# A change to a kernel

A Trainium2 kernel in raw Bass. Each change is traced through the code before it is run; then its result is given, and at the end why.

## The inputs

From the reference program:

~~~python
kernel_name = 'mk_prb_d1_jaxref_r4_a749c7'
~~~

The reference program's inputs, by name, type and shape:

~~~text
L0_attn_x: float32 [8, 512, 256]
L0_attn_Wq: float32 [256, 1024]
L0_attn_Wk: float32 [256, 1024]
L0_attn_Wv: float32 [256, 1024]
L0_attn_proj: float32 [64, 64]
L0_attn_Wo: float32 [1024, 256]
L0_attn_bo: float32 [256]
L0_ffn_g1: float32 [256]
L0_ffn_g2: float32 [256]
L0_ffn_wq: float32 [256, 256]
L0_ffn_wk: float32 [256, 64]
L0_ffn_wv: float32 [256, 64]
L0_ffn_wo: float32 [256, 256]
L0_ffn_gate: float32 [256, 4]
L0_ffn_w1: float32 [4, 256, 768]
L0_ffn_w2: float32 [4, 768, 256]
L0_ffn_w3: float32 [4, 256, 768]
~~~

## The kernel

This version passes the check below. Parts that the changes do not touch are left out, as marked.

~~~python
from contextlib import ExitStack
import concourse.bass as bass
from concourse import mybir
F32 = mybir.dt.float32
F32R = mybir.dt.float32r
BF16 = mybir.dt.bfloat16
ALU = mybir.AluOpType
ACT = mybir.ActivationFunctionType
AX = mybir.AxisListType.X
P = 128
B, S, D = 8, 512, 256
NJ = S // P
KT = D // P
# ... lines 14 to 16 left out
NH, NKV, HD = 16, 4, 16
NU = NH // 2
# ... lines 19 to 25 left out
NP_ = LH // 2
PW = 2 * LD + 1
CT = 32
NE, HID = 4, 768
NM = HID // P
class Steps:
    def __init__(self, sem, per):
        self.sem, self.per, self.b, self.k = sem, per, 0, 0
    def start(self, b):
        self.b, self.k = b, 0
    def link(self, eng, ins):
        self.k += 1
        assert self.k <= self.per, "more steps than counted"
        ins.then_inc(self.sem, 1)
        eng.wait_ge(self.sem, self.b * self.per + self.k)
    def end(self):
        assert self.k == self.per, (self.k, self.per)
def first(b):
    return isinstance(b, int) and b == 0
def mm3(nc, out, lh, ll, rh, rl, start, stop):
# ... lines 46 to 52 stand in the diff
    with ExitStack() as ctx:
        def sb(name, shape, dt=F32):
# ... lines 55 to 61 stand in the diff
        cos = sb("cos", [P, S])
        sin = sb("sin", [P, S])
        g1c = sb("g1c", [P, KT])
        WQ, WK, WV = 2 * D, 4 * 64, NKV * HD
        wA = [sb(f"wA{i}", [P, KT, WQ + WK + WV], F32R) for i in range(2)]
        wO = [sb(f"wO{i}", [P, KT, D], F32R) for i in range(2)]
        zrow = sb("zrow", [2, 1, S])
# ... lines 69 to 75 left out
        mhalf = sb("mhalf", [P, 2 * NJ])
        xr = sb("xr", [P, NJ, D])
        xrT = [sb(f"xrT{i}", [P, KT, S], F32R) for i in range(2)]
        rc = sb("rc", [P, 3, S])
        rs = sb("rs", [P, 3, S])
        raw = rc[:, 0:KT, :]
        mask = rs[:, 0, 0:P]
        qk = sb("qk", [P, 2, 3, S], F32R)
        qs = [sb(f"qs{i}", [P, NU, S], F32R) for i in range(2)]
        kp = [sb(f"kp{i}", [P, 2, NKV, S], F32R) for i in range(2)]
        v32 = [sb(f"v32{i}", [P, NJ, NKV, 32]) for i in range(2)]
        vnew = sb("vnew", [P, NJ, NKV, HD])
        negm = sb("negm", [P, NJ, P])
# ... lines 89 to 92 left out
        on2 = sb("on2", [P, NJ, D])
        o2T = [sb(f"o2T{i}", [P, KT, S], F32R) for i in range(2)]
        y2 = sb("y2", [P, NJ, D])
        ones = y2[0:1, 0:2, :].rearrange("p j d -> p (j d)").unsqueeze(1)
        ps = ctx.enter_context(nc.psum_tensor("ps", [P, 8, 512], F32))
# ... lines 98 to 104 stand in the diff
        ones_loaded = [sem(f"ones_loaded{i}") for i in range(2)]
        mask_turned = sem("mask_turned")
# ... lines 107 to 110 left out
        ln_steps = Steps(sem("ln_step"), 7)
        front_psum = sem("front_psum")
        front_evac = sem("front_evac")
        front_hi = sem("front_hi")
        parts_ready = sem("parts_ready")
        parts_steps = Steps(sem("parts_step"), 6)
        parts_stored = sem("parts_stored")
# ... lines 118 to 120 left out
        v_ready = sem("v_ready")
# ... lines 122 to 134 left out
        y2_stored = sem("y2_stored")
        NF, NM_, NX, NT = 9, 6 * NU, 5 * NU, 4
# ... lines 137 to 142 stand in the diff
        def order(f, m, e, t):
            E = [("exp", u, k) for u in range(NU) for k in range(5)] if e is not None else []
            out, ready = [], []
            rows_at = (9, 10) if e is not None else (6, 7)
            front_at = [rows_at[1] + 2 + (7 * n // 2 if e is not None else 3 * n) + k for n in range(NF) for k in range(2)]
# ... lines 148 to 179 left out
            if e is not None:
                out += quad(NQ - 1)
# ... lines 182 to 187 stand in the diff
            if f is not None and e is None:
                sp.wait_ge(zeros_ready, 2 - par)
                for a in range(2):
# ... lines 191 to 204 stand in the diff
                    r = 64 * a + SHIFT_ROW
                    sp.dma_start(qs[par][r:r + 1, :, :].bitcast(F32),
                                 negT[NU * a:NU * a + NU, :].bitcast(F32)).then_inc(shift_loaded, 16)
            if f is not None:
                load_stacks(sp, f, e, par, 1)
        def load_stacks(sp, f, e, par, half):
            q, k = qs[1 - par][:].bitcast(F32), kp[1 - par][:].bitcast(F32)
# ... lines 212 to 219 stand in the diff
                for r, h in PARTS_Q:
                    src = qk_d[h, 0:NH * HD, :].rearrange("(u a c) t -> a c u t", a=2, c=HD)
                    sp.dma_start(q[64 * a + r:64 * a + r + HD, us, :], src[a][:, us, :]).then_inc(stacked[half], 16)
                for r, h in PARTS_K:
                    src = qk_d[h, NH * HD:(NH + NKV) * HD, :].rearrange("(g c) t -> c g t", c=HD)
                    sp.dma_start(k[64 * a + r:64 * a + r + HD, a, gs, :], src[:, gs, :]).then_inc(stacked[half], 16)
# ... lines 226 to 234 stand in the diff
                        if not first(m):
                            pe.wait_ge(shift_evac, m)
                        pe.wait_ge(front_evac, NF * f)
                    if n < KT:
                        pe.wait_ge(xr_ready, NJ * f + NJ)
# ... lines 240 to 246 stand in the diff
                    else:
                        for j in (2 * k, 2 * k + 1):
                            for kt in range(KT):
                                l = [xrT[i][:, kt, j * P:(j + 1) * P] for i in range(2)]
                                w = [wA[i][:, kt, WQ + WK:] for i in range(2)]
# ... lines 252 to 255 left out
                elif what == "max":
                    j, heads = MUNITS[k]
                    i = 6 * n + k
                    if i == 0 and isinstance(m, int) and m < 2:
                        pe.wait_ge(ones_loaded[par], 32)
# ... lines 261 to 271 left out
                elif what == "shift":
                    pe.wait_ge(front_evac, NF * ((f if f is not None else B - 1) + 1))
# ... lines 274 to 279 left out
                elif what == "exp":
# ... lines 281 to 286 left out
                    at = 0
# ... lines 288 to 320 left out
                elif what == "tail":
# ... lines 322 to 330 left out
                    else:
                        j = 2 * (n - KT) + k
                        for kt in range(KT):
                            l = [o2T[h][:, kt, j * P:(j + 1) * P] for h in range(2)]
                            last = mm3(nc, ps[:, TAILB, k * D:(k + 1) * D], l[0], l[1],
                                       wO[0][:, kt, :], wO[1][:, kt, :], kt == 0, kt == KT - 1)
                    if k:
                        last.then_inc(tail_psum, 1)
        def act_part(act, f, m, e, t, par):
# ... lines 340 to 346 stand in the diff
                    q = n // 2
# ... lines 348 to 350 left out
                    bank = ps[:, banks[i % len(banks)], :]
# ... lines 352 to 357 left out
                    nc.scalar.activation(o, w, ACT.Exp, scale=HD ** -0.5).then_inc(exp_done, 1)
                elif what == "pv" and k == len(PV_PIECES) - 1:
# ... lines 360 to 362 left out
                    nc.scalar.copy(oT[:, n % 2, :], ps[:, PVB, :]).then_inc(pv_evac, 1)
                elif what == "tail" and n < KT and k:
                    act.wait_ge(tail_psum, NT * t + n + 1)
                    nc.scalar.copy(o2T[0][:, n, :], ps[:, TAILB, :]).then_inc(tail_hi, 1)
        def dve_part(dve, f, m, e, t, par):
            if m is not None:
                if not (isinstance(m, int) and m < 2):
                    dve.wait_ge(pv_done, NQ * (m - 1))
# ... lines 371 to 377 stand in the diff
                        dve.wait_ge(x_loaded, 16 * (f + 1))
                    for j in (2 * k, 2 * k + 1):
                        last = nc.vector.bn_stats(st[:, j, :], x_sb[:, j, :])
                    ln_steps.link(dve, last)
# ... lines 382 to 391 left out
                elif what == "rows":
                    if k == 0:
                        dve.wait_ge(roots_ready, f + 1)
                        ln_steps.link(dve, nc.vector.tensor_tensor(sc[:], inv[:, 0, :], inv[:, 1, :], ALU.mult))
                        ln_steps.end()
# ... lines 397 to 411 stand in the diff
                    else:
                        dve.wait_ge(front_psum, NF * f + n + 1)
                        nc.vector.tensor_copy(vnew[:], bank[:, 0:NJ * WV].rearrange("p (j g c) -> p j g c", j=NJ, c=HD)
                                              ).then_inc(front_evac, 1)
                elif what == "max":
# ... lines 417 to 420 left out
                    src = ps[:, MAXB + i % 3, 0:w * len(heads)].rearrange("p (a k) -> p a k", k=w)
                    if len(heads) == 2:
                        dst = negm[:, j, n:n + NU + 1:NU]
                    else:
                        dst = negm[:, j, heads[0] * NU + n:heads[0] * NU + n + 1]
                    nc.vector.tensor_reduce(dst, src, AX, ALU.max, negate=True).then_inc(max_evac, 1)
                elif what == "shift":
# ... lines 428 to 430 left out
                    nc.vector.tensor_copy(negT[:], ps[0:NH, FRONT, :]).then_inc(shift_evac, 1)
                elif what == "ot":
                    dve.wait_ge(ot_psum, NQ * e + n + 1)
                    o = ps[:, TAILB, :].rearrange("p (j s c) -> p j s c", j=NJ, s=4)
                    nc.vector.reciprocal(rsum[:], o[:, :, :, HD]).then_inc(ot_recip, 1)
                    dve.wait_ge(ot_recip, NQ * e + n + 1)
                    nc.vector.tensor_tensor(on2[:, :, n * 64:(n + 1) * 64].rearrange("p j (s c) -> p j s c", s=4),
                                            o[:, :, :, 0:HD], rsum[:].unsqueeze(3).broadcast_to([P, NJ, 4, HD]),
                                            ALU.mult).then_inc(ot_evac, 1)
                elif what == "tail" and k:
                    if n < KT:
                        dve.wait_ge(tail_hi, KT * t + n + 1)
                        nc.vector.tensor_tensor(o2T[1][:, n, :], ps[:, TAILB, :], o2T[0][:, n, :].bitcast(F32),
                                                ALU.subtract).then_inc(tail_evac, 1)
# ... lines 445 to 450 left out
                                              ps[:, TAILB, :].rearrange("p (j d) -> p j d", j=2)).then_inc(tail_evac, 1)
# ... lines 452 to 457 stand in the diff
            if not first(f):
                pool.wait_ge(xr_ready, NJ * f)
                pool.dma_start(x_sb[:], x_v[f]).then_inc(x_loaded, 16)
            pool.wait_ge(stats_ready, f + 1)
# ... lines 462 to 472 stand in the diff
                nc.gpsimd.tensor_tensor(qk[:, 1, T, :], rc[:, T, :], qk[:, 0, T, :].bitcast(F32),
                                        ALU.subtract).then_inc(parts_ready, 1)
# ... lines 475 to 489 left out
        def _(sp):
            sp.dma_start(ident[:], ident_d).then_inc(consts_loaded, 16)
            sp.dma_start(mask, mask_d).then_inc(consts_loaded, 16)
            sp.dma_start(cos[:], cos_d).then_inc(consts_loaded, 16)
            sp.dma_start(sin[:], sin_d).then_inc(consts_loaded, 16)
            sp.dma_start(g1c[:], g1.rearrange("(k p) -> p k", p=P), allow_slow_non_contiguous=True).then_inc(consts_loaded, 16)
            sp.dma_start(raw[:, :, 0:D], wq.rearrange("(k p) n -> p k n", p=P)).then_inc(weights_loaded, 16)
            sp.dma_start(raw[:, :, D:D + WV], wk.rearrange("(k p) n -> p k n", p=P)).then_inc(weights_loaded, 16)
            sp.dma_start(raw[:, :, D + WV:D + 2 * WV], wv.rearrange("(k p) n -> p k n", p=P)).then_inc(weights_loaded, 16)
            sp.dma_start(on2[:, 0:KT, :], wo.rearrange("(k p) n -> p k n", p=P)).then_inc(weights_loaded, 16)
            load_ahead(sp)
            program(sp, sync_part)
            sp.wait_ge(y2_stored, 16 * B)
        @block.tensor
# ... lines 504 to 571 stand in the diff
    with ExitStack() as ctx:
        def sb(name, shape, dt=F32):
# ... lines 574 to 581 stand in the diff
        WO = [sb(f"WO{i}", [P, NP_, D], F32R) for i in range(2)]
# ... lines 583 to 589 left out
        r1 = sb("r1", [P, NJ, D])
# ... lines 591 to 601 left out
        rdT = sb("rdT", [P, S], F32R)
        NQR = 4
        kvf = qs[:, 0:2, :].rearrange("p a (q c) -> p (a q) c", c=P)
        rd, rh = qs[:, 3, :], qs[:, 2, :].bitcast(F32R)
        QS = [sb(f"QS{i}", [P, NP_, S], F32R) for i in range(2)]
# ... lines 607 to 617 stand in the diff
        hi_made = sem("w_hi_made")
# ... lines 619 to 621 left out
        zeros_ready = sem("zeros2_ready")
# ... lines 623 to 631 left out
        ln_steps = Steps(sem("ln2_step"), 2)
# ... lines 633 to 704 left out
        def pe_part(pe, b, n):
            pe.wait_ge(ring_evac_dve, NRD * b + KT)
            for u in range(16):
                j, w, half = u // 4, (WK, WK, WV, WV)[u % 4], u % 2
# ... lines 709 to 744 left out
            for p in range(NP_):
                bank, at = NUM[p]
# ... lines 747 to 867 left out
        def dve_part(dve, b, n):
# ... lines 869 to 893 left out
            def kw(i):
                dve.wait_ge(kw_hi, NKW * b + i + 1)
                nc.vector.tensor_tensor(KW[1][:, 2 * i:2 * i + 2, :], ps[:, DB + i % 2, :].rearrange("p (a d) -> p a d", a=2),
                                        KW[0][:, 2 * i:2 * i + 2, :].bitcast(F32), ALU.subtract).then_inc(kw_lo, 1)
# ... lines 898 to 910 left out
            for a in range(2):
                dve.wait_ge(kv_hi, 2 * b + a + 1)
                nc.vector.tensor_tensor(diagonal(KV[1], a), diagonal(kvt, a), diagonal(KV[0], a).bitcast(F32),
                                        ALU.subtract).then_inc(kv_lo, 1)
# ... lines 915 to 923 left out
        def dve_rdt(dve, e):
            dve.wait_ge(rd_hi, e + 1)
            nc.vector.scalar_tensor_tensor(out=rdT[:], in0=rh.bitcast(F32), scalar=lowm[:, 0:1], in1=rd,
                                           op0=ALU.mult, op1=ALU.add).then_inc(rdt_ready, 1)
        def dve_finish(dve, e):
# ... lines 929 to 932 left out
            for p in range(NP_ // 2, NP_):
                dve.wait_ge(qs_hi, NP_ * e + p + 1)
                nc.vector.tensor_tensor(QS[1][:, p, :], qs[:, p % NQR, :], QS[0][:, p, :].bitcast(F32),
                                        ALU.subtract).then_inc(qs_lo, 1)
            for i in range(2):
                dve_z(dve, e, i)
        def pool_norm(pool, n):
            pool.wait_ge(stats_ready, n + 1)
            nc.gpsimd.tensor_tensor(inv[:], vin[:], mhalf[:], ALU.pow).then_inc(roots_ready, 1)
# ... lines 942 to 958 left out
        def pool_low(pool, e, n):
            for p in range(n):
                pool.wait_ge(qs_hi, NP_ * e + p + 1)
                nc.gpsimd.tensor_tensor(QS[1][:, p, :], qs[:, p % NQR, :], QS[0][:, p, :].bitcast(F32),
                                        ALU.subtract).then_inc(qs_lo, 1)
        def sync_load(sp, n):
            if not first(n):
                sp.wait_ge(r1_stored, 16 * n)
            sp.dma_start(r1[:], y2_v[n]).then_inc(y2_loaded, 16)
        def sync_part(sp, b, n):
            sp.wait_ge(r1_ready, b + 1)
            sp.dma_start(r1_v[b], r1[:]).then_inc(r1_stored, 16)
# ... lines 971 to 983 left out
            part(eng, B - 1, None)
# ... lines 985 to 994 stand in the diff
            sp.dma_start(qf[:, 4:7, :].rearrange("p a n -> p (a n)")[:, 0:NP_ * P + 1], sel_d).then_inc(sel_loaded, 16)
            sync_load(sp, 0)
            sp.dma_start(bob[:], bo.rearrange("(a d) -> a d", a=1).broadcast_to([P, D])).then_inc(bob_loaded, 16)
            program(sp, sync_part)
            sync_z(sp, B - 1)
            sp.wait_ge(z_stored, 16 * B)
# ... lines 1001 to 1012 stand in the diff
                        last = nc.tensor.transpose(ps[:, c // 512, c % 512:c % 512 + P],
                                                   (wq_raw, kf)[i][:, kt, p * P:(p + 1) * P], ident[:])
# ... lines 1015 to 1027 left out
            pe.wait_ge(zeros_ready, 3)
# ... lines 1029 to 1033 left out
        def _(act):
            for i, w in enumerate((WQ, WK)):
# ... lines 1036 to 1038 left out
                nc.scalar.copy(qf[:, 0:4, :], ps[:, 0:4, :]).then_inc(turned_copied, 1)
# ... lines 1040 to 1043 left out
                if i == 0:
                    act.wait_ge(wv_loaded, 16)
                    nc.scalar.copy(WV[0][:], va_k).then_inc(hi_made, 1)
            act_turn(act, 0)
            act.wait_ge(wo_loaded, 16)
            nc.scalar.copy(WO[0][:], wo_raw).then_inc(wo_hi_made, 1)
            act.wait_ge(lo_made, 2)
            act.wait_ge(pool_lo_made, 2)
            act.wait_ge(zeros_ready, 3)
            program(act, act_part)
# ... lines 1054 to 1060 stand in the diff
            pool_norm(pool, 0)
            pool.wait_ge(hi_made, KT + 1)
            nc.gpsimd.tensor_tensor(WV[1][:], va_k, WV[0][:].bitcast(F32), ALU.subtract).then_inc(pool_lo_made, 1)
            pool.wait_ge(wo_hi_made, 1)
            nc.gpsimd.tensor_tensor(WO[1][:], wo_raw, WO[0][:].bitcast(F32), ALU.subtract).then_inc(pool_lo_made, 1)
# ... lines 1066 to 1071 left out
        def _(dve):
            nc.vector.memset(epsb[:], LIN_EPS)
            nc.vector.memset(hm[:], 0.0).then_inc(zeros_ready, 1)
            dve.wait_ge(zeros_ready, 1)
# ... lines 1076 to 1078 left out
            last.then_inc(zeros_ready, 1)
            dve.wait_ge(zeros_ready, 2)
# ... lines 1081 to 1088 left out
            nc.vector.tensor_copy(SEL[:].rearrange("p q c -> p (q c)"), qf[:, 4:6, :].rearrange("p a n -> p (a n)")
                                  ).then_inc(zeros_ready, 1)
            dve.wait_ge(zeros_ready, 3)
            for i, w in enumerate((WQ, WK)):
                for kt in range(KT):
                    dve.wait_ge(hi_made, (KT + 1) * i + kt + 1)
                    last = nc.vector.tensor_tensor(w[1][:, kt, :].rearrange("p (b n) -> p b n", b=2),
                                                   ps[:, 4 + 2 * kt:6 + 2 * kt, :],
                                                   w[0][:, kt, :].rearrange("p (b n) -> p b n", b=2).bitcast(F32),
                                                   ALU.subtract)
                last.then_inc(lo_made, 1)
            dve_turn(dve, 0)
# ... lines 1101 to 1107 stand in the diff
    with ExitStack() as ctx:
        def sb(name, shape, dt=F32):
# ... lines 1110 to 1116 stand in the diff
        W1, W3 = ([sb(f"{n}{i}", [P, NE, KT, HID], F32R) for i in range(2)] for n in ("W1_", "W3_"))
        W2 = [sb(f"W2_{i}", [P, NE, NM, D], F32R) for i in range(2)]
# ... lines 1119 to 1130 stand in the diff
        ms = sb("ms", [P, NJ])
        inv = sb("inv3", [P, NJ])
        xfT = [sb(f"xfT{i}", [P, KT, S], F32R) for i in range(2)]
        NHR = 3
        hT = [sb(f"hT{i}", [P, NHR, S], F32R) for i in range(2)]
# ... lines 1136 to 1143 left out
        ps = ctx.enter_context(nc.psum_tensor("ps3", [P, 8, 512], F32))
        YB = 4
        consts_loaded = sem("consts3_loaded")
        w_loaded = [sem(f"w3_loaded{i}") for i in range(NST)]
        hi_steps = Steps(sem("w3_hi"), 3 * NE)
        w_split = sem("w3_split")
        gate_steps0 = Steps(sem("gate_prep"), 2)
        zeros_ready = sem("zeros3_ready")
        r1_loaded = sem("r1_loaded")
        z_loaded = sem("z_loaded")
        n_steps = Steps(sem("norm3_step"), 3)
# ... lines 1155 to 1162 left out
        gate_steps = Steps(sem("gate_step"), 10)
# ... lines 1164 to 1228 left out
        def act_turn(act, n):
            for kt in range(KT):
                act.wait_ge(xt_psum, KT * n + kt + 1)
                nc.scalar.copy(xfT[0][:, kt, :], ps[:, kt, :]).then_inc(xt_hi, 1)
# ... lines 1233 to 1280 left out
        def dve_gate(dve, n):
# ... lines 1282 to 1307 left out
            nc.vector.tensor_tensor(comb[:], comb[:], wide(lsum[:]), ALU.mult).then_inc(comb_ready, 1)
            s.end()
        comb_ready = sem("comb_ready")
        def dve_part(dve, b, n):
# ... lines 1312 to 1322 left out
            for i in range(NH_):
# ... lines 1324 to 1328 left out
                nc.vector.tensor_tensor(h32[:, i % 2, :], sl[:, i % 2, :], ps[:, 2 * (i % 2) + 1, :],
                                        ALU.mult).then_inc(h_ready, 1)
# ... lines 1331 to 1341 left out
        def pool_norm(pool, n):
            pool.wait_ge(ms_ready, n + 1)
            nc.gpsimd.tensor_tensor(inv[:], ms[:], mhalf[:], ALU.pow).then_inc(roots_ready, 1)
        def pool_part(pool, b, n):
            if n is not None:
                pool_load(pool, n)
            for i in range(NH_):
                pool.wait_ge(h_hi, NH_ * b + i + 1)
                nc.gpsimd.tensor_tensor(hT[1][:, i % NHR, :], h32[:, i % 2, :], hT[0][:, i % NHR, :].bitcast(F32),
                                        ALU.subtract).then_inc(h_lo, 1)
# ... lines 1352 to 1355 left out
        def pool_acc(pool, n):
            pool.wait_ge(z_loaded, 16 * (n + 1))
            pool.wait_ge(r1_loaded, 16 * (n + 1))
            nc.gpsimd.tensor_tensor(acc, acc, r1, ALU.add).then_inc(acc_ready, 1)
        def pool_load(pool, n):
# ... lines 1361 to 1363 left out
            pool.dma_start(r1, r1_v[n]).then_inc(r1_loaded, 16)
        def sync_part(sp, b, n):
            sp.wait_ge(y_evac, NE * (b + 1))
            sp.dma_start(out_v[b], acc).then_inc(out_stored, 16)
            sp.wait_ge(out_stored, 16 * (b + 1))
            if n is not None:
                sp.dma_start(acc, z_v[n]).then_inc(z_loaded, 16)
# ... lines 1371 to 1384 left out
        def dve_split(dve, i):
            e, k = CH[i]
            dve.wait_ge(w_loaded[i % NST], 16 * (i // NST + 1))
            if k < 2:
                w = (W1, W3)[k]
                src = staged[:, i % NST, :].rearrange("p (k n) -> p k n", n=HID)
# ... lines 1391 to 1397 left out
            else:
                src = staged[:, i % NST, :].rearrange("p (k n) -> p k n", n=D)
                hi_steps.link(dve, nc.vector.tensor_copy(W2[0][:, e, :, :], src))
                last = nc.vector.tensor_tensor(W2[1][:, e, :, :], src, W2[0][:, e, :, :].bitcast(F32), ALU.subtract)
            last.then_inc(w_split, 1)
# ... lines 1403 to 1409 stand in the diff
            sync_weights(sp, range(len(CH)))
# ... lines 1411 to 1417 stand in the diff
        @block.scalar
# ... lines 1419 to 1423 left out
        def _(pool):
            nc.gpsimd.memset(mhalf[:], -0.5).then_inc(zeros_ready, 1)
            pool.wait_ge(zeros_ready, 1)
# ... lines 1427 to 1429 left out
            program(pool, pool_part)
# ... lines 1431 to 1437 stand in the diff
            for kt in range(KT):
                last = nc.vector.scalar_tensor_tensor(out=G[1][:, kt, :], in0=graw[:, kt, :], scalar=g2c[:, kt:kt + 1],
                                                      in1=G[0][:, kt, :].bitcast(F32), op0=ALU.mult, op1=ALU.subtract)
            gate_steps0.link(dve, last)
# ... lines 1442 to 1448 left out
_INS = ['L0_attn_x', 'L0_attn_Wq', 'L0_attn_Wk', 'L0_attn_Wv', 'L0_attn_proj', 'L0_attn_Wo', 'L0_attn_bo',
        'L0_ffn_g1', 'L0_ffn_g2', 'L0_ffn_wq', 'L0_ffn_wk', 'L0_ffn_wv', 'L0_ffn_wo', 'L0_ffn_gate',
        'L0_ffn_w1', 'L0_ffn_w2', 'L0_ffn_w3']
def build(nc, t, out):
    qk_d = nc.dram_tensor("qk_scratch", (2, 3 * P, S), F32).ap()
    y2_d = nc.dram_tensor("y2_scratch", (B, S, D), F32).ap()
# ... lines 1455 to 1471 stand in the diff
    sel = np.zeros((P, NP_ * P + 1), dtype=np.float32)
    for p in range(NP_):
        for a in range(2):
            r, c = CT * (p % 4) + 2 * (p // 4) + a, p * P + a * LD
            sel[[r, r + CT // 2], c:c + LD] = 1.0
# ... lines 1477 to 1500 left out
~~~

## The check

Each version is built for the chip and then run in the instruction-level simulator with its race detector on. The run must end, and the outputs must be finite and agree with the reference within bounds. A version can fail by a data race, a semaphore race, a deadlock, NaN or inf, wrong values, a read of memory that it has not written, or a refusal by the build. The simulator fills memory that was never written with NaN and refuses most reads of bytes that still belong to an earlier tile. The race detector takes semaphore waits and drains, with what follows from them, as order. Queue order serves between TensorE's matmuls and transposes, except in the row-tile case below; on another engine it does not order a compute instruction's write after an earlier compute instruction's read, whatever the distance. It also counts as data races, when nothing orders them, two engines on one PSUM bank and 32-partition quadrant, reads included; two matmuls from different row tiles of one tiling mode into one bank and quadrant; and two Pool instructions in which different Q7 cores both read or both write the same 16 partitions, the cores being counted from each operand's start partition. A wait on an engine's compute instruction covers its earlier compute instructions. Most reads of SBUF or PSUM bytes last written under another tensor's name are refused, padding included.

## Change 1, to the kernel above

~~~diff
--- before.py
+++ after.py
@@ -46,7 +46,7 @@
     nc.tensor.matmul(out, lh, rh, start=start, stop=False)
     nc.tensor.matmul(out, lh, rl, start=False, stop=False)
     return nc.tensor.matmul(out, ll, rh, start=False, stop=stop)
-def softmax_attention(nc, x, g1, wq, wk, wv, wo, ident_d, mask_d, cos_d, sin_d, qk_d, y2_d, load_ahead):
+def softmax_attention(nc, x, g1, wq, wk, wv, wo, ident_d, mask_d, cos_d, sin_d, qk_d, y2_d, ident, load_ahead, zero_ahead):
     x_v = x.rearrange("b (j p) d -> b p j d", p=P)
     y2_v = y2_d.rearrange("b (j p) d -> b p j d", p=P)
     qk_v = qk_d.rearrange("h (T p) t -> p T h t", p=P)
@@ -55,7 +55,6 @@
             return ctx.enter_context(nc.sbuf_tensor(name, shape, dt))
         def sem(name):
             return ctx.enter_context(nc.semaphore(name))
-        ident = sb("ident", [P, P])
         identb = sb("identb", [P, P], BF16)
         maskM = sb("maskM", [P, P], BF16)
         maskE = sb("maskE", [P, P], BF16)
@@ -98,7 +97,7 @@
         FRONT, MAXB, EXPB, PVB, TAILB = 0, 1, 4, 6, 7
         consts_loaded = sem("consts_loaded")
         weights_loaded = sem("weights_loaded")
-        pool_prep = Steps(sem("pool_prep_step"), 1)
+        pool_prep = Steps(sem("pool_prep_step"), 2)
         dve_prep = Steps(sem("dve_prep_step"), 2)
         weights_ready = sem("weights_ready")
         zeros_ready = sem("zeros_ready")
@@ -137,6 +136,7 @@
         STACKS = 1 + 2 * 3 + 2 * 3
         MUNITS = [(3, (0,)), (3, (1,)), (2, (0,)), (2, (1,)), (1, (0, 1)), (0, (0, 1))]
         XUNITS = [[(0, 0)], [(0, 1), (0, 3)], [(1, 0)], [(1, 1), (1, 3)], [(0, 2), (1, 2)]]
+        T_ORDER = (2, 0, 1)
         STATS_AT, EXP_FROM = (0, 1, 3), 6
         TAIL_AT = [4, 5, 7, 8, 10, 11, 13, 14]
         PV_PIECES = ((0,), (1,), (2, 3))
@@ -182,6 +182,8 @@
             if m is not None:
                 out.insert(len(out) - 3 if e is not None else len(out), ("shift", 0, 0))
             return out
+        def front_bank(e, n):
+            return ps[:, FRONT if e is not None or n % 2 == 0 else EXPB, :]
         def exp_banks(m):
             return (EXPB, EXPB + 1) if m is not None else (EXPB, EXPB + 1, MAXB, MAXB + 1, MAXB + 2)
         def sync_part(sp, f, m, e, t, par):
@@ -191,14 +193,14 @@
                     r = 64 * a + SHIFT_ROW
                     sp.dma_start(kp[1 - par][r:r + 1, a, :, :].bitcast(F32), ones.broadcast_to([1, NKV, S])).then_inc(ones_loaded[1 - par], 16)
             if f is not None:
-                for T in range(3):
-                    sp.wait_ge(parts_ready, 3 * f + 1 + T)
+                for i, T in enumerate(T_ORDER):
+                    sp.wait_ge(parts_ready, 3 * f + 1 + i)
                     sp.dma_start(qk_v[:, T, :, :], qk[:, :, T, :].bitcast(F32)).then_inc(parts_stored, 16)
+                    if i == 1:
+                        load_stacks(sp, f, e, par, 0)
             if t is not None:
                 sp.wait_ge(tail_evac, NT * t + NT)
                 sp.dma_start(y2_v[t], y2[:]).then_inc(y2_stored, 16)
-            if f is not None:
-                load_stacks(sp, f, e, par, 0)
             if m is not None:
                 sp.wait_ge(shift_evac, m + 1)
                 for a in range(2):
@@ -212,8 +214,7 @@
             us, gs = slice(4 * half, 4 * half + 4), slice(2 * half, 2 * half + 2)
             if e is not None:
                 sp.wait_ge(exp_psum, NX * e + NX // 2 * (half + 1))
-            if half == 0:
-                sp.wait_ge(parts_stored, 16 * 3 * (f + 1))
+            sp.wait_ge(parts_stored, 16 * (3 * f + 2 + half))
             sp.dma_start(q[SHIFT_ROW:SHIFT_ROW + 65:64, us, :],
                          zrow[:].broadcast_to([2, NU // 2, S])).then_inc(stacked[half], 16)
             for a in range(2):
@@ -226,9 +227,14 @@
         def pe_part(pe, f, m, e, t, par):
             for what, n, k in order(f, m, e, t):
                 if what == "front":
-                    bank = ps[:, FRONT, :]
+                    bank = front_bank(e, n)
                     if k:
                         pass
+                    elif n and e is None:
+                        if n > 1:
+                            pe.wait_ge(front_evac, NF * f + (KT if n == KT else n - 1))
+                        if n == KT and first(f):
+                            pe.wait_ge(weights_ready, 2)
                     elif n:
                         pe.wait_ge(front_evac, NF * f + n)
                     elif m is not None:
@@ -240,7 +246,7 @@
                         for j in (2 * k, 2 * k + 1):
                             last = nc.tensor.transpose(bank[:, j * P:(j + 1) * P], xr[:, j, n * P:(n + 1) * P], ident[:])
                     elif n < 8:
-                        T, rot = (n - 2) // 2, n % 2
+                        T, rot = T_ORDER[(n - 2) // 2], n % 2
                         c = T * P + rot * D if T < 2 else WQ + rot * P
                         w = [wA[i][:, k, c:c + P] for i in range(2)]
                         last = mm3(nc, bank, w[0], w[1], xrT[0][:, k, :], xrT[1][:, k, :], k == 0, k == KT - 1)
@@ -340,7 +346,7 @@
             for what, n, k in order(f, m, e, t):
                 if what == "front" and n < KT and k:
                     act.wait_ge(front_psum, NF * f + n + 1)
-                    nc.scalar.copy(xrT[0][:, n, :], ps[:, FRONT, :]).then_inc(front_hi, 1)
+                    nc.scalar.copy(xrT[0][:, n, :], front_bank(e, n)).then_inc(front_hi, 1)
                 elif what == "exp":
                     i = 5 * n + k
                     act.wait_ge(exp_psum, NX * e + i + 1)
@@ -371,7 +377,7 @@
                 dve.wait_ge(front_evac, NF * (m + 1))
                 nc.vector.tensor_copy(v32[par][:, :, :, 0:HD], vnew[:]).then_inc(v_ready, 1)
             for what, n, k in order(f, m, e, t):
-                bank = ps[:, FRONT, :]
+                bank = front_bank(e, n)
                 if what == "stats" and k < 2:
                     if k == 0:
                         ln_steps.start(f)
@@ -397,15 +403,17 @@
                     for j in (2 * k, 2 * k + 1):
                         nc.vector.tensor_scalar(xr[:, j, :], x_sb[:, j, :], mv[:, j, 0:1], sc[:, j:j + 1],
                                                 ALU.subtract, ALU.mult).then_inc(xr_ready, 1)
+                    if first(f) and k:
+                        prepare_weights(dve)
                 elif what == "front" and k:
                     if n < KT:
                         dve.wait_ge(front_hi, KT * f + n + 1)
                         nc.vector.tensor_tensor(xrT[1][:, n, :], bank, xrT[0][:, n, :].bitcast(F32),
                                                 ALU.subtract).then_inc(front_evac, 1)
                     elif n < 8:
-                        T, rot = (n - 2) // 2, n % 2
+                        T, rot = T_ORDER[(n - 2) // 2], n % 2
                         dve.wait_ge(front_psum, NF * f + n + 1)
-                        if rot == 0 and T == 0 and not first(f):
+                        if n == KT and not first(f):
                             dve.wait_ge(parts_ready, 3 * f)
                         nc.vector.tensor_tensor((rs if rot else rc)[:, T, :], bank, (sin if rot else cos)[:],
                                                 ALU.mult).then_inc(front_evac, 1)
@@ -452,6 +460,42 @@
         def zero_stacks(i):
             nc.gpsimd.memset(qs[i][:].bitcast(F32), 0.0)
             nc.gpsimd.memset(kp[i][:].bitcast(F32), 0.0).then_inc(zeros_ready, 1)
+        def prepare_weights(dve):
+            dve.wait_ge(weights_loaded, 16 * 4)
+            for kt in range(KT):
+                ins = nc.vector.tensor_scalar(raw[:, kt, 0:D + 2 * WV], raw[:, kt, 0:D + 2 * WV],
+                                              g1c[:, kt:kt + 1], None, ALU.mult)
+            dve_prep.link(dve, ins)
+            hi, lo = wA
+            q = raw[:, :, 0:D]
+            def halves(ap):
+                return ap.rearrange("p k (h c) -> p k h c", c=HD)
+            for kt in range(KT):
+                qv = raw[:, kt, 0:D].rearrange("p (h c) -> p h c", c=HD)
+                kv = raw[:, kt, D:D + WV].rearrange("p (h c) -> p h c", c=HD)
+                nc.vector.tensor_copy(hi[:, kt, 0:D], raw[:, kt, 0:D])
+                nc.vector.tensor_copy(hi[:, kt, WQ + WK:], raw[:, kt, D + WV:D + 2 * WV])
+                for src, at, n in ((qv, D, D), (kv, WQ + P, WV), (kv, WQ + P + WV, WV)):
+                    dst = hi[:, kt, at:at + n].rearrange("p (h c) -> p h c", c=HD)
+                    nc.vector.tensor_scalar(dst[:, :, 0:8], src[:, :, 8:16], -1.0, None, ALU.mult)
+                    nc.vector.tensor_copy(dst[:, :, 8:16], src[:, :, 0:8])
+                for at in (WQ, WQ + WV):
+                    nc.vector.tensor_copy(hi[:, kt, at:at + WV], raw[:, kt, D:D + WV])
+            dve_prep.link(dve, nc.vector.tensor_copy(wO[0][:], on2[:, 0:KT, :]))
+            for kt in range(KT):
+                h32 = hi[:, kt, :].bitcast(F32)
+                qv = raw[:, kt, 0:D].rearrange("p (h c) -> p h c", c=HD)
+                kv = raw[:, kt, D:D + WV].rearrange("p (h c) -> p h c", c=HD)
+                for src, at, n in ((raw[:, kt, 0:D], 0, D), (raw[:, kt, D:D + WV], WQ, WV),
+                                   (raw[:, kt, D:D + WV], WQ + WV, WV), (raw[:, kt, D + WV:D + 2 * WV], WQ + WK, WV)):
+                    nc.vector.tensor_tensor(lo[:, kt, at:at + n], src, h32[:, at:at + n], ALU.subtract)
+                for src, at, n in ((qv, D, D), (kv, WQ + P, WV), (kv, WQ + P + WV, WV)):
+                    dst = lo[:, kt, at:at + n].rearrange("p (h c) -> p h c", c=HD)
+                    h = h32[:, at:at + n].rearrange("p (h c) -> p h c", c=HD)
+                    nc.vector.scalar_tensor_tensor(out=dst[:, :, 0:8], in0=src[:, :, 8:16], scalar=-1.0, in1=h[:, :, 0:8],
+                                                   op0=ALU.mult, op1=ALU.subtract)
+                    nc.vector.tensor_tensor(dst[:, :, 8:16], src[:, :, 0:8], h[:, :, 8:16], ALU.subtract)
+            nc.vector.tensor_tensor(wO[1][:], on2[:, 0:KT, :], wO[0][:].bitcast(F32), ALU.subtract).then_inc(weights_ready, 1)
         def pool_part(pool, f, m, e, t, par):
             if f is None:
                 return
@@ -462,11 +506,19 @@
             nc.gpsimd.tensor_tensor(inv[:].rearrange("p a j -> p (a j)"), vin[:].rearrange("p a j -> p (a j)"),
                                     mhalf[:], ALU.pow).then_inc(roots_ready, 1)
             if first(f):
+                nc.gpsimd.memset(ones, 1.0)
+                for i in range(2):
+                    nc.gpsimd.memset(v32[i][:], 0.0)
+                nc.gpsimd.memset(negm[:], 0.0)
+                pool_prep.link(pool, nc.gpsimd.memset(zrow[:], 0.0))
+                for i in range(2):
+                    nc.gpsimd.memset(v32[i][:, :, :, HD:HD + 1], 1.0)
+                zero_stacks(0)
                 zero_stacks(1)
             parts_steps.start(f)
-            for T in range(3):
-                pool.wait_ge(front_evac, NF * f + 2 * T + 4)
-                if T == 0 and not first(f):
+            for i, T in enumerate(T_ORDER):
+                pool.wait_ge(front_evac, NF * f + 2 * i + 4)
+                if i == 0 and not first(f):
                     pool.wait_ge(parts_stored, 16 * 3 * f)
                 parts_steps.link(pool, nc.gpsimd.tensor_tensor(qk[:, 0, T, :], rc[:, T, :], rs[:, T, :], ALU.add))
                 parts_steps.link(pool, nc.gpsimd.tensor_tensor(rc[:, T, :], rc[:, T, :], rs[:, T, :], ALU.add))
@@ -504,68 +556,25 @@
         def _(pe):
             pe.wait_ge(consts_loaded, 16 * 5)
             nc.tensor.transpose(ps[:, TAILB, 0:P], mask, ident[:]).then_inc(mask_turned, 1)
-            pe.wait_ge(weights_ready, 2)
             program(pe, pe_part)
         @block.scalar
         def _(act):
             program(act, act_part)
         @block.gpsimd
         def _(pool):
-            nc.gpsimd.memset(mhalf[:], -0.5)
+            pool_prep.link(pool, nc.gpsimd.memset(mhalf[:], -0.5))
             pool.dma_start(x_sb[:], x_v[0]).then_inc(x_loaded, 16)
-            nc.gpsimd.memset(ones, 1.0)
-            for i in range(2):
-                nc.gpsimd.memset(v32[i][:], 0.0)
-            nc.gpsimd.memset(negm[:], 0.0)
-            pool_prep.link(pool, nc.gpsimd.memset(zrow[:], 0.0))
-            for i in range(2):
-                nc.gpsimd.memset(v32[i][:, :, :, HD:HD + 1], 1.0)
-            zero_stacks(0)
             program(pool, pool_part)
         @block.vector
         def _(dve):
+            zero_ahead()
             dve.wait_ge(consts_loaded, 16 * 5)
             nc.vector.tensor_copy(identb[:], ident[:])
             nc.vector.tensor_copy(maskM[:], mask)
             dve.wait_ge(mask_turned, 1)
             nc.vector.tensor_copy(maskE[:], ps[:, TAILB, 0:P]).then_inc(weights_ready, 1)
-            dve.wait_ge(weights_loaded, 16 * 4)
-            for kt in range(KT):
-                ins = nc.vector.tensor_scalar(raw[:, kt, 0:D + 2 * WV], raw[:, kt, 0:D + 2 * WV],
-                                              g1c[:, kt:kt + 1], None, ALU.mult)
-            dve_prep.link(dve, ins)
-            hi, lo = wA
-            q = raw[:, :, 0:D]
-            def halves(ap):
-                return ap.rearrange("p k (h c) -> p k h c", c=HD)
-            for kt in range(KT):
-                qv = raw[:, kt, 0:D].rearrange("p (h c) -> p h c", c=HD)
-                kv = raw[:, kt, D:D + WV].rearrange("p (h c) -> p h c", c=HD)
-                nc.vector.tensor_copy(hi[:, kt, 0:D], raw[:, kt, 0:D])
-                nc.vector.tensor_copy(hi[:, kt, WQ + WK:], raw[:, kt, D + WV:D + 2 * WV])
-                for src, at, n in ((qv, D, D), (kv, WQ + P, WV), (kv, WQ + P + WV, WV)):
-                    dst = hi[:, kt, at:at + n].rearrange("p (h c) -> p h c", c=HD)
-                    nc.vector.tensor_scalar(dst[:, :, 0:8], src[:, :, 8:16], -1.0, None, ALU.mult)
-                    nc.vector.tensor_copy(dst[:, :, 8:16], src[:, :, 0:8])
-                for at in (WQ, WQ + WV):
-                    nc.vector.tensor_copy(hi[:, kt, at:at + WV], raw[:, kt, D:D + WV])
-            dve_prep.link(dve, nc.vector.tensor_copy(wO[0][:], on2[:, 0:KT, :]))
-            for kt in range(KT):
-                h32 = hi[:, kt, :].bitcast(F32)
-                qv = raw[:, kt, 0:D].rearrange("p (h c) -> p h c", c=HD)
-                kv = raw[:, kt, D:D + WV].rearrange("p (h c) -> p h c", c=HD)
-                for src, at, n in ((raw[:, kt, 0:D], 0, D), (raw[:, kt, D:D + WV], WQ, WV),
-                                   (raw[:, kt, D:D + WV], WQ + WV, WV), (raw[:, kt, D + WV:D + 2 * WV], WQ + WK, WV)):
-                    nc.vector.tensor_tensor(lo[:, kt, at:at + n], src, h32[:, at:at + n], ALU.subtract)
-                for src, at, n in ((qv, D, D), (kv, WQ + P, WV), (kv, WQ + P + WV, WV)):
-                    dst = lo[:, kt, at:at + n].rearrange("p (h c) -> p h c", c=HD)
-                    h = h32[:, at:at + n].rearrange("p (h c) -> p h c", c=HD)
-                    nc.vector.scalar_tensor_tensor(out=dst[:, :, 0:8], in0=src[:, :, 8:16], scalar=-1.0, in1=h[:, :, 0:8],
-                                                   op0=ALU.mult, op1=ALU.subtract)
-                    nc.vector.tensor_tensor(dst[:, :, 8:16], src[:, :, 0:8], h[:, :, 8:16], ALU.subtract)
-            nc.vector.tensor_tensor(wO[1][:], on2[:, 0:KT, :], wO[0][:].bitcast(F32), ALU.subtract).then_inc(weights_ready, 1)
             program(dve, dve_part)
-def linear_attention(nc, x, wk, wv, proj, wo, bo, ident_d, sel_d, y2_d, z_d, r1_d, qs, wq_loaded):
+def linear_attention(nc, x, wk, wv, wo, bo, sel_d, y2_d, z_d, r1_d, ident, pblk, qs, ahead_loaded):
     def tiles(ap):
         return ap.rearrange("b (j p) d -> b p j d", p=P)
     x_v, y2_v, z_v, r1_v = map(tiles, (x, y2_d, z_d, r1_d))
@@ -574,8 +583,6 @@
             return ctx.enter_context(nc.sbuf_tensor(name, shape, dt))
         def sem(name):
             return ctx.enter_context(nc.semaphore(name))
-        ident = sb("ident2", [P, P])
-        pblk = sb("pblk", [P, P])
         bob = sb("bob", [P, D])
         mhalf = sb("mhalf2", [P, NJ])
         WQ, WK, WV = ([sb(f"{n}{i}", [P, KT, INNER], F32R) for i in range(2)] for n in ("WQ", "WK", "WV"))
@@ -607,11 +614,9 @@
         ps = ctx.enter_context(nc.psum_tensor("ps2", [P, 8, 512], F32))
         RING, KVB, DENB, DB, YB = 0, 2, 4, 5, 7
         NUM = [(KVB + i // 3, (i % 3) * PW) for i in range(NP_)]
-        consts_loaded = sem("consts2_loaded")
         wk_loaded = sem("wk_loaded")
         wv_loaded = sem("wv_loaded")
         wo_loaded = sem("wo_loaded")
-        pblk_zero = sem("pblk_zero")
         turned = sem("w_turned")
         turned_copied = sem("w_turned_copied")
         folded = sem("w_folded")
@@ -985,10 +990,6 @@
         block = ctx.enter_context(nc.Block())
         @block.sync
         def _(sp):
-            sp.dma_start(ident[:], ident_d).then_inc(consts_loaded, 16)
-            sp.wait_ge(pblk_zero, 1)
-            for a in range(2):
-                sp.dma_start(pblk[64 * a:64 * a + 64, 64 * a:64 * a + 64], proj).then_inc(consts_loaded, 16)
             sp.dma_start(kf[:, 0:2, :], wk.rearrange("(k p) n -> p k n", p=P)).then_inc(wk_loaded, 16)
             sp.dma_start(va_k, wv.rearrange("(k p) n -> p k n", p=P)).then_inc(wv_loaded, 16)
             sp.dma_start(wo_raw, wo.rearrange("(k p) n -> p k n", p=P)).then_inc(wo_loaded, 16)
@@ -1001,12 +1002,11 @@
             sp.wait_ge(r1_stored, 16 * B)
         @block.tensor
         def _(pe):
-            pe.wait_ge(consts_loaded, 16 * 3)
             for i in range(2):
                 if i:
                     pe.wait_ge(wk_loaded, 16)
                 else:
-                    pe.wait_ge(wq_loaded, 16)
+                    pe.wait_ge(ahead_loaded, 16 * 3)
                 for p in range(NP_):
                     for kt in range(KT):
                         c = p * D + kt * P
@@ -1054,7 +1054,6 @@
             act_finish(act, B - 1)
         @block.gpsimd
         def _(pool):
-            nc.gpsimd.memset(pblk[:], 0.0).then_inc(pblk_zero, 1)
             nc.gpsimd.memset(mhalf[:], -0.5).then_inc(mhalf_ready, 1)
             pool.wait_ge(mhalf_ready, 1)
             pool_load(pool, 0)
@@ -1101,7 +1100,7 @@
             dve_r1(dve, 0)
             program(dve, dve_part)
             dve_finish(dve, B - 1)
-def experts(nc, g2, gate, w1, w2, w3, ident_d, z_d, r1_d, out):
+def experts(nc, g2, gate, w1, w2, w3, ident, z_d, r1_d, out, room):
     def tiles(ap):
         return ap.rearrange("b (j p) d -> b p j d", p=P)
     z_v, r1_v, out_v = map(tiles, (z_d, r1_d, out))
@@ -1110,7 +1109,6 @@
             return ctx.enter_context(nc.sbuf_tensor(name, shape, dt))
         def sem(name):
             return ctx.enter_context(nc.semaphore(name))
-        ident = sb("ident3", [P, P])
         g2c = sb("g2c", [P, KT])
         mhalf = sb("mhalf3", [P, NJ])
         graw = sb("graw", [P, KT, NE])
@@ -1119,12 +1117,8 @@
         G = [sb(f"G{i}", [P, KT, NE], F32R) for i in range(2)]
         WC, NST = KT * HID, 3
         staged = sb("staged", [P, NST, WC])
-        work = sb("work", [P, 5 * 1024])
-        r1 = work[:, 0:1024].rearrange("p (j d) -> p j d", j=NJ)
-        xf = work[:, 1024:2048].rearrange("p (j d) -> p j d", j=NJ)
-        acc = work[:, 2048:3072].rearrange("p (j d) -> p j d", j=NJ)
-        sl = work[:, 3072:4096].rearrange("p (i n) -> p i n", i=2)
-        h32 = work[:, 4096:5120].rearrange("p (i n) -> p i n", i=2)
+        r1, xf, acc = (sb(name, [P, NJ, D])[:] for name in ("r1_3", "xf", "acc"))
+        sl, h32 = room[:, 0:2, :], room[:, 2:4, :]
         st = sb("st3", [P, NJ, 6])
         pad = sb("pad3", [P, 1])
         mv = sb("mv3", [P, NJ, 2])
@@ -1403,7 +1397,6 @@
         block = ctx.enter_context(nc.Block())
         @block.sync
         def _(sp):
-            sp.dma_start(ident[:], ident_d).then_inc(consts_loaded, 16)
             sp.dma_start(g2c[:], g2.rearrange("(k p) -> p k", p=P), allow_slow_non_contiguous=True).then_inc(consts_loaded, 16)
             sp.dma_start(graw[:], gate.rearrange("(k p) e -> p k e", p=P)).then_inc(consts_loaded, 16)
             sp.dma_start(acc, z_v[0]).then_inc(z_loaded, 16)
@@ -1411,7 +1404,7 @@
             program(sp, sync_part)
         @block.tensor
         def _(pe):
-            pe.wait_ge(consts_loaded, 16 * 3)
+            pe.wait_ge(consts_loaded, 16 * 2)
             pe_turn(pe, 0)
             pe_gate(pe, 0)
             program(pe, pe_part)
@@ -1431,7 +1424,7 @@
         @block.vector
         def _(dve):
             nc.vector.memset(over[:], 0.0)
-            dve.wait_ge(consts_loaded, 16 * 3)
+            dve.wait_ge(consts_loaded, 16 * 2)
             for kt in range(KT):
                 last = nc.vector.tensor_scalar(G[0][:, kt, :], graw[:, kt, :], g2c[:, kt:kt + 1], None, ALU.mult)
             gate_steps0.link(dve, last)
@@ -1455,17 +1448,24 @@
     z_d = nc.dram_tensor("z_scratch", (B, S, D), F32).ap()
     r1_d = nc.dram_tensor("r1_scratch", (B, S, D), F32).ap()
     with ExitStack() as ctx:
-        qs = ctx.enter_context(nc.sbuf_tensor("qs", [P, 4, S], F32))
-        wq_loaded = ctx.enter_context(nc.semaphore("wq_loaded"))
+        ident, pblk, qs = (ctx.enter_context(nc.sbuf_tensor(name, shape, F32))
+                           for name, shape in (("ident", [P, P]), ("pblk", [P, P]), ("qs", [P, 4, S])))
+        pblk_zero, ahead_loaded = (ctx.enter_context(nc.semaphore(name)) for name in ("pblk_zero", "ahead_loaded"))
         def load_ahead(sp):
             sp.dma_start(qs[:].rearrange("p a n -> p (a n)").rearrange("p (k n) -> p k n", k=KT),
-                         t['L0_attn_Wq'].rearrange("(k p) n -> p k n", p=P)).then_inc(wq_loaded, 16)
+                         t['L0_attn_Wq'].rearrange("(k p) n -> p k n", p=P)).then_inc(ahead_loaded, 16)
+            sp.wait_ge(pblk_zero, 1)
+            for a in range(2):
+                sp.dma_start(pblk[64 * a:64 * a + 64, 64 * a:64 * a + 64], t['L0_attn_proj']).then_inc(ahead_loaded, 16)
+        def zero_ahead():
+            nc.vector.memset(pblk[:], 0.0).then_inc(pblk_zero, 1)
         softmax_attention(nc, t['L0_attn_x'], t['L0_ffn_g1'], t['L0_ffn_wq'], t['L0_ffn_wk'], t['L0_ffn_wv'],
-                          t['L0_ffn_wo'], t['ident'], t['mask'], t['cos'], t['sin'], qk_d, y2_d, load_ahead)
-        linear_attention(nc, t['L0_attn_x'], t['L0_attn_Wk'], t['L0_attn_Wv'], t['L0_attn_proj'], t['L0_attn_Wo'],
-                         t['L0_attn_bo'], t['ident'], t['sel'], y2_d, z_d, r1_d, qs, wq_loaded)
-    experts(nc, t['L0_ffn_g2'], t['L0_ffn_gate'], t['L0_ffn_w1'], t['L0_ffn_w2'], t['L0_ffn_w3'], t['ident'],
-            z_d, r1_d, out)
+                          t['L0_ffn_wo'], t['ident'], t['mask'], t['cos'], t['sin'], qk_d, y2_d,
+                          ident, load_ahead, zero_ahead)
+        linear_attention(nc, t['L0_attn_x'], t['L0_attn_Wk'], t['L0_attn_Wv'], t['L0_attn_Wo'], t['L0_attn_bo'],
+                         t['sel'], y2_d, z_d, r1_d, ident, pblk, qs, ahead_loaded)
+        experts(nc, t['L0_ffn_g2'], t['L0_ffn_gate'], t['L0_ffn_w1'], t['L0_ffn_w2'], t['L0_ffn_w3'], ident, z_d,
+                r1_d, out, qs)
 def constants():
     import numpy as np
     q, k = np.arange(P)[:, None], np.arange(P)[None, :]
~~~

### Trace

1. Hunks in order.
- `softmax_attention` takes `ident`, `zero_ahead`; its own `ident` tile goes.
- `pool_prep` grows from 1 step to 2.
- `T_ORDER = (2, 0, 1)` is added, and `front_bank(e, n)`: bank 0, or bank 4 (EXPB) for odd n with no exp stage.
- `sync_part` stores T in that order and calls `load_stacks(..., 0)` after the second store; the wait becomes `16 * (3 * f + 2 + half)`.
- `pe_part` gets new front waits and takes `weights_ready` at n == KT; ACT and DVE use the new bank.
- DVE runs `prepare_weights` after the second `rows` item of f = 0.
- Pool moves `ones`, `v32`, `negm`, `zrow` and `zero_stacks(0)` from the block's start into `pool_part`, after the `pow`.
- `pblk`, `ident`, `qs` become shared by all phases; `ahead_loaded` counts Wq and two proj DMAs; `experts` takes `sl`, `h32` from `qs`, and `work` is split up.

2. `pool_prep`: per = 2. The `mhalf` link waits for 1, the `zrow` link for 2; k never exceeds 2. `mhalf` is thus ordered before the `pow`, and the zero memset of `v32` before the 1.0 memset of column HD.

3. Front banks, f = 0. n = 0 uses bank 0, n = 1 bank 4 with no wait. n = 2 (bank 0) waits `front_evac` 2, so n = 0 is out; n = 3 (bank 4) also waits 2, so n = 1 is out; n = 4 waits 3; n = 8 waits 7, so n = 6 is out. At f = 1, m = 0, n = 0 waits `NF * f` = 9, which covers f = 0's n = 7 in bank 4. Could exp matmuls of e = 0 meet f = 1's last use of bank 4? The shift of that stage does `pe.wait_ge(front_evac, NF * (... + 1))` = 18 first. Ordered.

4. Weight preparation. `raw` is `rc[:, 0:KT, :]` and `mask` lies in `rs[:, 0, 0:P]`; does DVE overwrite them while it still reads? DVE's first write to rc/rs is at n = 2, after `front_psum` 3; PE issues that n = 2 only after `weights_ready` 2, which the last instruction of `prepare_weights` raises. Semaphore order exists. The two `dve_prep` links separate scaling, hi and lo. For a deadlock, PE's n = 0 and n = 1 would have to be held by the weights; they need only `xr_ready` and `ident`, and DVE needs only `weights_loaded`. SP's new `pblk_zero` wait is met by DVE's very first instruction. No cycle.

5. Stores. At f = 0 SP issues T = 2 and T = 0, then half 0 waits 32; only those two DMAs have been issued, so 32 means both landed. Half 0 reads q rows 0 to 127 (T = 0) and k rows from 256 (T = 2). Half 1 waits 48. Pool's i-th T waits `front_evac` 4, 6, 8, matching DVE's order. Counts agree.

6. The Pool move: what ordered its memsets against other engines before? Before the change they stood ahead of the `pow` in Pool's queue, so `roots_ready` >= 1, which DVE takes in `rows` k == 0, covered them all ("a wait on an engine's compute instruction covers its earlier compute instructions"). Now Pool's order is `pow` with `roots_ready`, then `ones`, `v32[0]`, `v32[1]`, `negm`, `zrow`, column HD, the stacks. That wait covers none of them. Each consumer needs its own line.

7. `ones`, `zrow`, `qs`, `kp`: SP does `sp.wait_ge(zeros_ready, 2 - par)` in both stages without exp. Pool's memsets precede `zero_stacks(0)`'s increment, so even value 1 covers `ones` and `zrow`. With f = 0 writing stack 1, value 2 is needed and `2 - par` with par = 0 gives it. Closed. `negm`: at m = 0 PE's first max waits `ones_loaded[par]` 32, which comes from SP after `zeros_ready`; DVE's reduce follows that PE work. Closed through the chain.

8. `v32`: at m = 0 DVE begins `dve_part` with
`dve.wait_ge(front_evac, NF * (m + 1))`
`nc.vector.tensor_copy(v32[par][:, :, :, 0:HD], vnew[:])`.
`pv_done` is skipped for m < 2. `front_evac` is raised by DVE itself. Pool's `nc.gpsimd.memset(v32[i][:], 0.0)` writes the same bytes, both slots, columns 0 to 31. Does any earlier DVE wait follow from that memset?
- Stats of f = 0 must finish before the `pow`, so nothing there, printed or left out, can wait on the later memset without deadlock.
- `rows`: `roots_ready` 1, raised before the memset.
- `front` n < 2: `front_hi` from ACT, which waits `front_psum` only.
- `front` n = 2..8: `front_psum` from PE; PE's waits in f = 0 are `front_evac`, `weights_ready`, `xr_ready`, `consts_loaded`: none from Pool.
- `parts_ready` is taken under `not first(f)`, and for f = 1 only at n == KT, after the copy.
- `x_loaded` 32 and `roots_ready` 2 also come after the copy in DVE's queue.
So no semaphore path leads from the memset to the copy. The engines have independent streams, synchronized only through semaphores, as the Trainium skill's architecture overview says. The body of `program` is left out, but it is shared by all engines and the printed parts carry the waits.

9. Would the real time separate them? Pool's `v32` memsets come early, while DVE is still busy with weights and fronts, so values probably come out right. The race detector, however, counts only waits and drains as order between these two engines, so write against write on `v32` stays unordered. At m = 1 the copy sits behind f = 1's `parts_ready` 3, which Pool raises after its memsets, so only the first slot is exposed.

10. Remaining places. `pblk` is zeroed by DVE, SP waits `pblk_zero` 1, and linear's PE waits `ahead_loaded` 48, which is all three DMAs. `ident` is loaded once and read under the same name throughout. `sl` and `h32` are [P, 2, 512] views of `qs`, written before reading under the name `qs`. `consts_loaded` in `experts` falls to two DMAs, with waits of 32. SBUF growth is about half a KiB per phase; a total cannot be formed.

11. Weighing: front banks, weights, stores and shared tiles close. The moved `v32` memset lost the `roots_ready` cover and the first `v32` copy on DVE has no other. That is unordered on every schedule and met at m = 0, so a data race between Pool and DVE is the forecast.

Verdict before the run: it fails with a data race (chance of passing: 7 in 100).

### Result

The version failed with a data race.

~~~text
RaceCondition: Single-core race (core 0)
WRITE(v320) without proper synchronization with prior op WRITE(v320) which is Pool instruction #10, but this WRITE is only synchronized with Pool instructions through #8.
Prior Instruction I-5099 :  PL Memset out=[dt.float32@v320_set:[[512, 128], [1, 512]]] mode=Const constant=0 
Current Instruction I-5420 : DVE TensorCopy wait:S[front_evac]>=9 out=[dt.float32@v320_set:[[512, 128], [32, 16], [1, 16]]] in=[dt.float32@vnew_set:[[256, 128], [1, 256]]]  update:S[v_ready]++1
~~~

## Trying a fix

Steps 6 and 8 found this: v320 is `v32[0]`, the prior write Pool's zero memset (#10). The copy's `front_evac` >= 9 leaves DVE synchronized with Pool only through #8. A wait on `zeros_ready` before the first copy must replace the lost cover.

~~~diff
--- before.py
+++ after.py
@@ -375,4 +375,6 @@
                 if not (isinstance(m, int) and m < 2):
                     dve.wait_ge(pv_done, NQ * (m - 1))
+                if first(m):
+                    dve.wait_ge(zeros_ready, 1)
                 dve.wait_ge(front_evac, NF * (m + 1))
                 nc.vector.tensor_copy(v32[par][:, :, :, 0:HD], vnew[:]).then_inc(v_ready, 1)
~~~

`zeros_ready` 1 comes from `zero_stacks(0)`, after every moved memset of `v32`, `negm` and `ones`, so the first copy and all later DVE work follow them. Pool needs nothing from stage m = 0 to reach it, so no cycle arises. The remaining risk is a hidden fault: T = 2 is now stored first and might meet the previous batch's half 1 reads of `qk_d`, whose `stacked` waits are left out. Chance of passing: 77 in 100.

The patched version failed with a data race.

~~~text
RaceCondition: Single-core race (core 0)
WRITE(qk_scratch) without proper synchronization with prior op READ(qk_scratch) that updates stacked1 to 192, but this WRITE only waited on stacked1 >= 0. Both are SDMA packets (numbered per (queue, engine) ring, over the whole run, in the order their producers registered them): prior is packets on HWDGE queue of SP (qSPDynamicHW) engines 0,1,2,3,4,5,6,7,8,9,10,11,12,13,14,15 (#41 on engine 0); current is packets on HWDGE queue of SP (qSPDynamicHW) engines 0,1,2,3,4,5,6,7,8,9,10,11,12,13,14,15 (#45 on engine 0): the two DMAs spray these bytes over their engines differently (or the simulator do [cut]
[cut]
~~~

### A second try, on top of the first

The first fault is gone and another that it hid now shows. The message, cut at its end, sets a write of `qk_scratch` against a read that takes stacked1 to 192, with no wait on stacked1. `load_stacks` gives each half 1 + 2 * 3 + 2 * 3 = 13 increments, so 192 = 16 * 12 is the 12th DMA of f = 0's half 1, a `PARTS_K` load from rows of T = 2. `T_ORDER` now stores T = 2 first in f = 1, after only `parts_ready` 4; before, it went last. SP's order does not make spread DMAs wait. The first store needs `stacked[1]` at 16 * STACKS * f. Half 0 needs none: the store in that position was T = 0 before, whose rows half 0 reads too, and it passed.

~~~diff
--- before.py
+++ after.py
@@ -194,4 +194,6 @@
                     sp.dma_start(kp[1 - par][r:r + 1, a, :, :].bitcast(F32), ones.broadcast_to([1, NKV, S])).then_inc(ones_loaded[1 - par], 16)
             if f is not None:
+                if not first(f):
+                    sp.wait_ge(stacked[1], 16 * STACKS * f)
                 for i, T in enumerate(T_ORDER):
                     sp.wait_ge(parts_ready, 3 * f + 1 + i)
~~~

At f = 1 the wait is for 208, all 13 DMAs of the previous half 1, so every read precedes the store of T = 2. Later stores follow on SP. These DMAs were issued in the previous stage, so the wait cannot block itself, and later increments are issued after it. A wrong count is unlikely, since `STACKS` equals the printed sum; a third hidden fault in a later stage is the remaining risk. Chance of passing: 84 in 100.

The patched version passed the check.

The pass bears out both waits together; the patched version was not run on a chip. The patch cures both faults with real order and keeps the store order. It adds two waits: DVE's first `v32` copy waits for Pool, and SP's first store from f = 1 on waits for the previous half 1 loads. "Half 0 needs none" rests on left-out waits for `stacked[0]`; no race on it was reported.

## Why change 1 failed

For `v32` the check's rule decides: only waits and drains order two engines, and a wait on an engine's compute instruction covers its earlier compute instructions. The Trainium skill's architecture page agrees that engines synchronize only through semaphores. Before the change the memsets stood before the `pow`, so `roots_ready` covered them.

The run showed a second fault, a write after a read in `qk_scratch`. Within one queue of one DMA engine a later packet's write comes after an earlier packet's read, but nothing orders packets across engines, and the Trainium skill's DMA page says the same of the 16 engines. SP's program order is therefore no protection when a load and a store are spread differently. Before the change the rows of T = 2 were stored last in a stage, likely behind a left-out PE wait on the half 1 loads; as the first store they go out ahead of that.

On a chip a late memset would zero v; timing makes that unlikely, but nothing forbids it (not run).

The trace in hindsight. Step 6 saw that `roots_ready` no longer covers the moved memsets, and step 8 followed the missing path to the `v32` copy at m = 0, the very pair in the first message.

The stores were closed too soon. Step 5 checked that each load follows its stores, but not that the next stage's stores follow the loads. Its "Counts agree" holds for the first direction only, and step 11's "stores ... close" is false: the first try's run raced there. The forecast was right all the same, since the `v32` fault showed first.

Three more steps were false in part, with no effect on the verdict. Step 10: "SBUF growth is about half a KiB per phase". The softmax phase gains `pblk`, 512 bytes per partition. `experts` trades 20480 of `work` for 12288 plus the 8192 of `qs` and gains 512. The linear phase gains 0, since `ident`, `pblk` and `qs` were all there before.

Step 7 has the parity reversed. The first message's copy at m = 0 writes `v320`, so `par` is 0 at f = 1; PE's wait on `ones_loaded[par]` there is met by SP's `ones_loaded[1 - par]` of f = 0, so f = 0 has `par` = 1. It writes stack 0 and waits for 1, and f = 1 writes stack 1 and waits for 2; the closing holds, since value 1 already stands behind `ones`, `zrow`, `negm` and stack 0.

Step 4 calls n = 2 "DVE's first write to rc/rs". The scaling in `prepare_weights` writes `raw`, a view of `rc`, in place before that; it stands behind `weights_loaded` and ahead of a `dve_prep` link, so the order argued there holds.

Step 8 leaned on the unprinted body of `program` and on unprinted Vector lines; the first message settles it. The patched version keeps the front banks, `T_ORDER`, the moved weight preparation and the shared tiles, and it passed with them.

To carry over. When initialising memsets are moved behind an instruction whose semaphore other engines wait on, list every consumer of those bytes and find, for each, a wait, its own or one reached through a chain of waits, on an increment by a compute instruction or a drain of the memset's engine at or after the memset's new place. When stores to a scratch buffer are reordered, check both directions: each load after its store, and each next store after the previous loads of the same rows. Between DMAs that SP issues, queue order serves only for a write after a read, and only where both move the same bytes in one ring; elsewhere a semaphore wait, direct or through a chain, must give the order.
